# A change to a kernel

A Trainium2 kernel in Tile for eight cores. Each change is traced through the code before it is run; then its result is given, and at the end why.

## The inputs

From the reference program:

~~~python
kernel_name = 'mk_macaron_d1_jaxref_r4_055775'
_drawn_inputs = setup_float32
def setup_float32(seed: int=0):
    np.random.seed(seed)
    _w = jnp.asarray
    def _L0_attn_setup():
        import jax, jax.numpy as jnp
        import numpy as np
        D_MODEL = 256
        D_STATE = 16
        D_CONV = 4
        EXPAND = 2
        D_INNER = D_MODEL * EXPAND
        B_SZ = 2
        SEQ = 1024
        key = jax.random.key(0)
        ks = jax.random.split(key, 11)
        rn = lambda i, shape, scale=1.0: jax.random.normal(ks[i], shape, jnp.float32) * scale
        return {'x': rn(0, (B_SZ, SEQ, D_MODEL)), 'W_in': rn(1, (D_MODEL, D_INNER), D_MODEL ** (-0.5)), 'b_in': rn(2, (D_INNER,), 0.01), 'conv_w': rn(3, (D_INNER, 1, D_CONV), 0.1), 'conv_b': rn(4, (D_INNER,), 0.01), 'A': rn(5, (D_STATE, D_STATE), 0.1), 'Bp': rn(6, (D_STATE,)), 'Cp': rn(7, (D_STATE,)), 'Dp': rn(8, (1,)), 'W_out': rn(9, (D_INNER, D_MODEL), D_INNER ** (-0.5)), 'b_out': rn(10, (D_MODEL,), 0.01)}
    _L0_attn_in = _L0_attn_setup()
    def _L0_ffn_setup():
        import jax, jax.numpy as jnp
        import numpy as np
        B, S, H, F, E = (1, 512, 256, 512, 8)
        def _swiglu(x, wg, wu, wd):
            return jax.nn.silu(x @ wg.T) * (x @ wu.T) @ wd.T
        key = jax.random.key(0)
        ks = jax.random.split(key, 8)
        sc = 1.0 / np.sqrt(H)
        scf = 1.0 / np.sqrt(F)
        return {'hidden_states': jax.random.normal(ks[0], (B, S, H), jnp.float32), 'gate_w': jax.random.normal(ks[1], (E, H), jnp.float32) * sc, 'shared_gate': jax.random.normal(ks[2], (F, H), jnp.float32) * sc, 'shared_up': jax.random.normal(ks[3], (F, H), jnp.float32) * sc, 'shared_down': jax.random.normal(ks[4], (H, F), jnp.float32) * scf, 'r_gate': jax.random.normal(ks[5], (E, F, H), jnp.float32) * sc, 'r_up': jax.random.normal(ks[6], (E, F, H), jnp.float32) * sc, 'r_down': jax.random.normal(ks[7], (E, H, F), jnp.float32) * scf}
    _L0_ffn_in = _L0_ffn_setup()
    _d = {'L0_attn_x': _L0_attn_in['x'], 'L0_attn_W_in': _L0_attn_in['W_in'], 'L0_attn_b_in': _L0_attn_in['b_in'], 'L0_attn_conv_w': _L0_attn_in['conv_w'], 'L0_attn_conv_b': _L0_attn_in['conv_b'], 'L0_attn_A': _L0_attn_in['A'], 'L0_attn_Bp': _L0_attn_in['Bp'], 'L0_attn_Cp': _L0_attn_in['Cp'], 'L0_attn_Dp': _L0_attn_in['Dp'], 'L0_attn_W_out': _L0_attn_in['W_out'], 'L0_attn_b_out': _L0_attn_in['b_out'], 'L0_ffn_gate_w': _L0_ffn_in['gate_w'], 'L0_ffn_shared_gate': _L0_ffn_in['shared_gate'], 'L0_ffn_shared_up': _L0_ffn_in['shared_up'], 'L0_ffn_shared_down': _L0_ffn_in['shared_down'], 'L0_ffn_r_gate': _L0_ffn_in['r_gate'], 'L0_ffn_r_up': _L0_ffn_in['r_up'], 'L0_ffn_r_down': _L0_ffn_in['r_down']}
    _x0 = _d['L0_attn_x']
    _d['L0_attn_x'] = jax.random.normal(jax.random.fold_in(jax.random.key(0), 1), (2, 2048, 256), dtype=_x0.dtype)
    del _x0
    return _d
def setup_float32(seed=0):
    import zlib
    import numpy as np
    out = dict(_drawn_inputs(seed))
    spreads = {}
    factors = {'L0_attn_b_in': 5.005, 'L0_attn_b_out': 4.562}
    for name, (base, spread) in spreads.items():
        noise = np.random.default_rng([zlib.crc32(name.encode()), seed]).standard_normal(out[name].shape)
        drawn = base * np.exp(spread * noise) if base else spread * noise
        out[name] = jnp.asarray(drawn.astype(out[name].dtype))
    for name, factor in factors.items():
        out[name] = (out[name] * factor).astype(out[name].dtype)
    return out
def setup_inputs():
    return {k: jnp.asarray(v).astype(jnp.bfloat16) for k, v in setup_float32(0).items()}
~~~

## The kernel

This version passes the check below. Parts that the changes do not touch are left out, as marked.

~~~python
import numpy as np
from concourse import bass, mybir
from concourse.alu_op_type import AluOpType as ALU
from concourse.libnrt import PhysicalAddress, get_dma_mask_from_physical, logical_to_physical_core_id
F32 = mybir.dt.float32
BF = mybir.dt.bfloat16
F16 = mybir.dt.float16
BF_NP = mybir.dt.np(BF)
ACTF = mybir.ActivationFunctionType
AX = mybir.AxisListType
CAP = 32
def input_shard_spec():
    return {
        "L0_attn_x": ("core_a", ("core_b", "hbm"), None),
    }
def _tables():
    sel = np.zeros((8, 16, 384), BF_NP)
    sel1 = np.zeros((8, 128, 8), np.float32)
    for me in range(8):
        q = me % 4
        for d in (1, 2, 3):
            if q - d >= 0:
# ... lines 23 to 28 left out
    cf = np.zeros((128, 64), np.float32)
# ... lines 30 to 39 left out
    cb[:, 384:416] = np.tile(128.0 * np.arange(8), 4)[None, :]
# ... lines 41 to 48 left out
def kernel(tc, ins, outs):
# ... lines 50 to 59 left out
    scr = nc.dram_tensor("kscr", [128 * 640], BF)
# ... lines 61 to 66 left out
    ):
        def psum(shape, dt=F32):
            return psp.tile(shape, dt, tag="ps", name="ps")
        def psum_t(shape, dt=F32):
            return ptr.tile(shape, dt, tag="ptr", name="ptr")
        def psum_s(shape, dt=F32):
            return pset.tile(shape, dt, tag="pset", name="pset")
        pid = nc.sync.partition_id()
        tab1 = per.tile([128, 256], mybir.dt.uint16, name="tab1")
        nc.scalar.dma_start(tab1[:], t1_d[:, :])
        x0b = per.tile([128, 4, 256], BF, name="x0b")
        nc.sync.dma_start(x0b[:], x[0].rearrange("(i p) d -> p i d", p=128))
        ones1 = per.tile([128, 128], BF, name="ones1")
        nc.gpsimd.memset(ones1[:], 1.0)
        gw = per.tile([8, 256], BF, name="gw")
        nc.scalar.dma_start(gw[:], ins["L0_ffn_gate_w"][:, :])
        nat = {}
        def load_nat(nm, src, p_tiles, free, eng):
            t = per.tile([128, p_tiles, free], BF, name=nm)
            eng.dma_start(t[:], src.rearrange("(t p) f -> p t f", p=128))
            nat[nm] = t
# ... lines 88 to 90 left out
        tab2 = per.tile([128, 672], mybir.dt.uint16, name="tab2")
        nc.sync.dma_start(tab2[:], t2_d[:, :])
        A0 = per.tile([16, 16], BF, name="A0")
        nc.sync.dma_start(A0[:], ins["L0_attn_A"][:, :])
        bc = per.tile([16, 2], BF, name="bc")
        nc.sync.dma_start(bc[:, 0:1], ins["L0_attn_Bp"][:].unsqueeze(1))
        nc.sync.dma_start(bc[:, 1:2], ins["L0_attn_Cp"][:].unsqueeze(1))
        mine = lambda nm: ins[nm][bass.ds(pid, 1)].rearrange("a f d -> (a f) d")
        load_nat("ng", mine("L0_ffn_r_gate"), 4, 256, nc.sync)
        load_nat("nu", mine("L0_ffn_r_up"), 4, 256, nc.sync)
        load_nat("nd", mine("L0_ffn_r_down"), 2, 512, nc.sync)
        load_nat("sd", ins["L0_ffn_shared_down"][:], 2, 512, nc.sync)
        load_nat("win", ins["L0_attn_W_in"][:], 2, 512, nc.sync)
        load_nat("wout", ins["L0_attn_W_out"][:], 4, 256, nc.sync)
        dp = per.tile([1, 512], BF, name="dp")
        nc.gpsimd.memset(dp[:, 1:512], 0.0)
        nc.sync.dma_start(dp[:, 0:1], ins["L0_attn_Dp"][:].unsqueeze(0))
        selt = per.tile([16, 384], BF, name="selt")
        nc.sync.dma_start(selt[:], sel_d[bass.ds(pid, 1)].rearrange("a i f -> (a i) f"))
        sel1t = per.tile([128, 8], F32, name="sel1t")
        nc.sync.dma_start(sel1t[:], sel1_d[bass.ds(pid, 1)].rearrange("a i f -> (a i) f"))
        idf = per.tile([128, 128], F32, name="idf")
        nc.sync.dma_start(idf[:], idf_d[:, :])
        cw = per.tile([128, 4, 4], BF, name="cw")
        nc.sync.dma_start(cw[:], ins["L0_attn_conv_w"][:].rearrange("(t p) o j -> p t (o j)", p=128))
        rows = per.tile([1, 256], BF, name="rows")
        nc.sync.dma_start(rows[:], ins["L0_attn_b_out"][:].unsqueeze(0))
        bor = rows[:]
        boc = per.tile([128, 2], BF, name="boc")
        cb = per.tile([128, 2, 4], BF, name="cb")
# ... lines 121 to 125 left out
        cf = tab1[:, 128:256].bitcast(F32)
# ... lines 127 to 129 left out
        ones_b = cbt[:, 128:256]
# ... lines 131 to 135 left out
        id16f = cf[0:16, 32:48]
        def turn(src, src_tiles, free):
            n = free // 128
            ps = psum_t([128, n, src_tiles * 128], BF)
            for t in range(src_tiles):
                for k in range(n):
                    nc.tensor.transpose(ps[:, k, t * 128:(t + 1) * 128], src[:, t, k * 128:(k + 1) * 128], ident)
            return ps
        def transpose_w(dst, src, src_tiles, free, eng):
            ps = turn(src, src_tiles, free)
            (nc.scalar.copy if eng is nc.scalar else eng.tensor_copy)(dst, ps[:])
        WG = per.tile([128, 2, 512], BF, name="WG")
        WU = per.tile([128, 2, 512], BF, name="WU")
        WD = per.tile([128, 4, 256], BF, name="WD")
        SG = per.tile([128, 2, 512], BF, name="SG")
        SU = per.tile([128, 2, 512], BF, name="SU")
        SD = per.tile([128, 4, 256], BF, name="SD")
        def stats(src, tiles, scale=None):
            n = len(tiles)
            st = wk.tile([128, n, 6], F32, name="st%d" % n)
            mv = wk.tile([128, n, 2], F32, name="mv%d" % n)
            for j, i in enumerate(tiles):
                nc.vector.bn_stats(st[:, j, :], src(i))
            for j in range(n):
                nc.vector.bn_aggr(mv[:, j, :], st[:, j, :])
            ve = wk.tile([128, n], F32, name="ve%d" % n)
            if scale is None:
                nc.vector.tensor_scalar(ve[:], mv[:, :, 1], 1e-5, None, ALU.add)
            else:
                nc.vector.tensor_scalar(ve[:], mv[:, :, 1], scale, 1e-5, ALU.mult, ALU.add)
            rstd = wk.tile([128, n], F32, name="rstd%d" % n)
            nc.gpsimd.tensor_tensor(rstd[:], ve[:], cf[:, 16:16 + n], ALU.pow)
            return mv, rstd
        class Ffn:
            pass
        def ffn_state(tag):
            f = Ffn()
            f.tag = tag
            f.xh = wk.tile([128, 4, 256], BF, name="xh")
            f.xT = wk.tile([128, 2, 512], BF, name="xT")
            f.PT = wk.tile([128, 2, 4, 128], BF, name="PT", bufs=1)
            f.xr = []
            f.me = wk.tile([128, 4, 8], BF, name="me")
            f.sc = []
            f.res = None
            f.oh = []
            return f
        def flip(f, h, pool):
            ps = pool([128, 2, 256], BF)
            for j in range(2):
                for k in range(2):
                    nc.tensor.transpose(ps[:, k, j * 128:(j + 1) * 128], f.xh[:, 2 * h + j, k * 128:(k + 1) * 128], ident)
            return ps
        def flipped(f, h, ps):
            nc.scalar.copy(f.xT[:, :, h * 256:(h + 1) * 256], ps[:])
        def choose(f, tiles, lg):
            n = len(tiles)
            T_ = lambda nm, shape, dt=F32: wk.tile([128, *shape], dt, name="%s%d" % (nm, n))
# ... lines 194 to 206 left out
        def rank_in(n, oh, rk, fresh):
            nc.tensor.matmul(rk, ones_b[0:1, :], e128[:, 0:n * 8], start=fresh, stop=False, skip_group_check=True)
            nc.tensor.matmul(rk, tri, oh[:], start=False, stop=True, skip_group_check=True)
        def place(n, oh, rk):
            t1 = wk.tile([128, n, 8], F32, name="t1%d" % n)
            nc.vector.tensor_mul(t1[:], rk, oh[:])
            pos = wk.tile([128, n], F32, name="pos%d" % n)
            nc.vector.reduce_sum(pos[:], t1[:], AX.X)
            return pos
        def squash(f, mr, n):
            sc = wk.tile([128, n], F32, name="sc%d" % n)
            nc.scalar.activation(sc[:], mr[:], ACTF.Tanh, scale=0.5)
            nc.vector.tensor_scalar(sc[:], sc[:], 0.5, 0.5, ALU.mult, ALU.add)
            f.sc += [sc[:, j:j + 1] for j in range(n)]
            return sc
        def xhat(f, src, i, rstd, nmr, j, act):
            if act:
                nc.scalar.activation(f.xh[:, i, :], src(i), ACTF.Identity, bias=nmr[:, j:j + 1], scale=rstd[:, j:j + 1])
            else:
                nc.vector.tensor_scalar(f.xh[:, i, :], src(i), rstd[:, j:j + 1], nmr[:, j:j + 1], ALU.mult, ALU.add)
        def pick(pos, sc, off):
            P = wk.tile([128, 2, 256], BF, name="P")
            for j in range(2):
                nc.vector.tensor_scalar(P[:, j, :], iota, pos[:, off + j:off + j + 1], sc[:, off + j:off + j + 1], ALU.is_equal, ALU.mult)
            return P
        def gather_rows(f, h, P, pool):
            dps = []
            for k in range(2):
                d = pool([128, 2, 256])
                for j in range(2):
                    nc.tensor.matmul(d[:, j, :], f.xh[:, 2 * h + j, k * 128:(k + 1) * 128], P[:, j, :], start=True, stop=True)
                dps.append(d)
            return dps
        def send_rows(f, h, dps):
            xs = wk.tile([128, 8, 2, 2, 32], BF, name="xs")
            for k in range(2):
                (nc.vector.tensor_copy if k else nc.scalar.copy)(xs[:, :, k], dps[k][:].rearrange("p j (e s) -> p e j s", e=8))
            r = wk.tile([128, 8, 128], BF, name="xr")
            f.xr.append(r)
            with tc.collective(replica_groups=groups, shared_outs=[r[:]], sems=1, stream="x%d" % h) as cc:
                inc = cc.remote_dma_broadcast_einops(r[:], xs[:].rearrange("p e k j s -> p e (k j s)"), remote_sem=cc.sems[0],
                                                     rearrange="R p S f -> S p R f")
                cc.wait_inc(cc.sems[0], inc, acquire=[r[:]])
        def spread(tiles, pos):
            n = len(tiles)
            posb = wk.tile([128, n, 128], F16, name="posb%d" % n)
            nc.scalar.copy(posb[:], pos[:].unsqueeze(2).to_broadcast([128, n, 128]))
            return posb
        def onehots(f, tiles, posb):
            n = len(tiles)
            pb = psum_s([128, n, 128])
            for j in range(n):
                nc.tensor.matmul(pb[:, j, :], posb[:, j, :], ident16, start=True, stop=True)
            for sh in range(2):
                nc.vector.tensor_scalar(f.PT[:, sh, tiles[0]:tiles[-1] + 1, :], pb[:], tg[:, sh:sh + 1], None, ALU.is_equal)
        def past_slots(f, tiles, oh, pos):
            n = len(tiles)
            t2 = wk.tile([128, n, 8], F32, name="t2%d" % n)
            e8 = cbt[:, 256:264].unsqueeze(1).to_broadcast([128, n, 8])
            nc.vector.tensor_tensor(t2[:], pos[:].unsqueeze(2).to_broadcast([128, n, 8]), e8, ALU.subtract)
            nc.vector.scalar_tensor_tensor(f.me[:, tiles[0]:tiles[-1] + 1, :], t2[:], float(CAP), oh[:], ALU.is_ge, ALU.mult)
        def count_past(f):
            cnt = psum_s([1, 32])
            nc.tensor.matmul(cnt[:], ones_b[:, 0:1], f.me[:].rearrange("p i e -> p (i e)"), start=True, stop=True)
            f.flag = per.tile([1, 1], mybir.dt.int32, name="flag" + f.tag)
            with nc.allow_low_precision(reason="a count of at most 512"):
                nc.vector.reduce_sum(f.flag[:], cnt[:], AX.X)
        def overflow(f):
            rv = nc.values_load(f.flag[:], min_val=0, max_val=512, skip_runtime_bounds_check_because="a count of this core's 512 tokens")
            with tc.If(rv > 0):
                xo = per.tile([128, 4, 256], BF, name="xo" + f.tag)
                xoT = per.tile([128, 2, 512], BF, name="xoT" + f.tag)
                ovo = per.tile([128, 4, 256], BF, name="ovo" + f.tag)
# ... lines 280 to 288 left out
                code = per.tile([128, 4], F32, name="code" + f.tag)
                ce = per.tile([128, 4, 8], F32, name="ce" + f.tag)
                e9 = per.tile([128, 8], F32, name="e9" + f.tag)
# ... lines 292 to 295 left out
                with tc.For_i(0, 8, 1) as e:
                    W = {}
                    for nm, src, n, free in (("g", "gate", 4, 256), ("u", "up", 4, 256), ("d", "down", 2, 512)):
                        wn = per.tile([128, n, free], BF, name="on" + nm + f.tag, tag="on" + nm)
                        nc.sync.dma_start(wn[:], ins["L0_ffn_r_" + src][bass.ds(e, 1)].rearrange("a (t p) f -> p (a t) f", p=128))
                        W[nm] = per.tile([128, free // 128, n * 128], BF, name="ot" + nm + f.tag, tag="ot" + nm)
# ... lines 302 to 306 left out
                    ho = per.tile([128, 4, 512], BF, name="ho" + f.tag, tag="ho")
# ... lines 308 to 314 left out
                    for i in range(4):
# ... lines 316 to 318 left out
                        m = per.tile([128, 1], F32, name="om%s%d" % (f.tag, i), tag="om")
# ... lines 320 to 324 left out
        def gated(parts, dst, n, hook=None):
# ... lines 326 to 333 left out
            sg = wk.tile([128, 512], BF, name="sg")
# ... lines 335 to 339 left out
        def w_of(W, fi):
            return lambda k: W[:, k, fi * 128:(fi + 1) * 128]
        def ffn_begin(f):
            f.hs = wk.tile([128, 4, 512], BF, name="hs", bufs=1)
            f.hE = [wk.tile([128, 4, 512], BF, name="hE%d" % h, bufs=1) for h in range(2)]
            f.yr, f.acc, f.sum = {}, {}, {}
        def shared(f, h, pairs=(0, 1), hook=None):
            for pr in pairs:
                parts = [(w_of(SG, fi), w_of(SU, fi), lambda k: f.xT[:, k, h * 256:(h + 1) * 256], slice(a * 256, (a + 1) * 256))
                         for a, fi in enumerate((2 * pr, 2 * pr + 1))]
                gated(parts, f.hs[:, 2 * pr:2 * pr + 2, h * 256:(h + 1) * 256], 2, hook)
        def expert(f, h, fis=range(4), hook=None):
            v = f.xr[h][:].rearrange("p c (k t s) -> p k t c s", k=2, t=4)
            for fi in fis:
                gated([(w_of(WG, fi), w_of(WU, fi), lambda k: v[:, k], slice(0, 512))], f.hE[h][:, fi, :], 1, hook)
        def expert_tile(f, i, pairs=(0, 1)):
            h, j = i // 2, i % 2
            v = f.xr[h][:].rearrange("p c (k t s) -> p k t c s", k=2, t=4)
            for pr in pairs:
                parts = [(w_of(WG, fi), w_of(WU, fi), lambda k: v[:, k, 2 * j:2 * j + 2], slice(a * 256, (a + 1) * 256))
                         for a, fi in enumerate((2 * pr, 2 * pr + 1))]
                gated(parts, f.hE[h][:, 2 * pr:2 * pr + 2, j * 256:(j + 1) * 256], 2)
        def down_tile(f, i):
            h, j = i // 2, i % 2
            ys = wk.tile([128, 2, 256], BF, name="ys%d" % j)
# ... lines 365 to 369 left out
            r = wk.tile([128, 2, 256], BF, name="yr%d" % j)
# ... lines 371 to 374 left out
        def down(f, h, hook=None):
            ys = [wk.tile([128, 2, 256], BF, name="ys%d" % tp) for tp in range(2)]
            for tp in range(2):
                y = psum([128, 2, 256])
                for tt in range(2):
                    t = 2 * tp + tt
                    for fi in range(4):
                        nc.tensor.matmul(y[:, tt, :], f.hE[h][:, fi, t * 128:(t + 1) * 128], WD[:, fi, :], start=fi == 0, stop=fi == 3)
                if hook is not None:
                    hook()
                (nc.vector.tensor_copy if tp else nc.scalar.copy)(ys[tp][:], y[:])
            f.yr[h] = [wk.tile([128, 2, 256], BF, name="yr%d" % tp) for tp in range(2)]
            with tc.collective(replica_groups=groups, shared_outs=[r[:] for r in f.yr[h]], sems=2, stream="y%d" % h) as cc:
                incs = [cc.remote_dma_broadcast_einops(r[:], y[:], remote_sem=sem, rearrange="R (S p) t f -> S (R p) t f")
                        for r, y, sem in zip(f.yr[h], ys, cc.sems)]
                for r, inc, sem in zip(f.yr[h], incs, cc.sems):
                    cc.wait_inc(sem, inc, acquire=[r[:]])
        def shared_down(f, h, apart=False):
            if apart:
                banks = [psum_t([128, 256]), psum_s([128, 256])]
                for j in range(2):
                    f.sum[2 * h + j] = banks[j][:]
            else:
                a = psum_t([128, 2, 256])
                f.acc[h] = a
                for j in range(2):
                    f.sum[2 * h + j] = a[:, j, :]
            for j in range(2):
                i = 2 * h + j
                for fi in range(4):
                    nc.tensor.matmul(f.sum[i], f.hs[:, fi, i * 128:(i + 1) * 128], SD[:, fi, :],
                                     start=fi == 0 and (apart or j == 0), stop=False, skip_group_check=True)
                if f.res is not None:
                    nc.tensor.matmul(f.sum[i], f.res[0], f.res[1][:, i, :], start=False, stop=False, skip_group_check=True)
        def combine(f, i):
            for sh in range(2):
                nc.tensor.matmul(f.sum[i], f.PT[:, sh, i, :], f.yr[i // 2][i % 2][:, sh, :],
                                 start=False, stop=sh == 1, skip_group_check=True)
        f1 = ffn_state("a")
        all4 = [0, 1, 2, 3]
        src0 = lambda i: x0b[:, i, :]
        ET = mybir.EngineType
        order = lambda: tc.manual_schedule(engines={ET.PE, ET.Activation, ET.DVE})
        RL = per.tile([16, 128], F32, name="RL")
        Q = per.tile([16, 128], F32, name="Q")
        RLb = per.tile([16, 516], BF, name="RLb")
        RLl = per.tile([16, 512], BF, name="RLl")
        kb = per.tile([128, 640], BF, name="kb")
        T = per.tile([128, 512], BF, name="T")
        PW = per.tile([128, 4, 48], BF, name="PW")
        Sb = per.tile([128, 515], BF, name="Sb")
        M0 = per.tile([128, 515], BF, name="M0")
        W0 = per.tile([16, 2, 128], BF, name="W0")
        Winc = per.tile([128, 2, 512], BF, name="Winc")
        sel1b = per.tile([128, 4], BF, name="sel1b")
        bo128 = per.tile([128, 256], BF, name="bo128")
        WoG = per.tile([128, 4, 16], BF, name="WoG")
        bog = per.tile([128, 16], BF, name="bog")
        ident2 = per.tile([128, 128], BF, name="ident2")
        cwf = per.tile([128, 4, 6], F32, name="cwf")
        hqb = per.tile([16, 2, 128], BF, name="hqb")
        nc.gpsimd.memset(kb[:, 0:128], 0.0)
        nc.gpsimd.memset(bog[:], 0.0)
        nc.gpsimd.memset(bo128[:], 0.0)
        pw = {}
        def power(a, b):
            np_ = psum_s([16, 32])
            nc.tensor.matmul(np_[:, 0:16], pw[a][:, 16:32], pw[b][:, 0:16], start=True, stop=True)
            nc.tensor.matmul(np_[:, 16:32], pw[b][:, 0:16], pw[a][:, 16:32], start=True, stop=True)
            pw[a + b] = per.tile([16, 32], F32, name="PP%d" % (a + b))
            nc.vector.tensor_copy(pw[a + b][:], np_[:])
        def setup_steps():
            pw[1] = per.tile([16, 32], F32, name="PP1")
            nc.scalar.activation(pw[1][:, 0:16], A0[:], ACTF.Tanh)
            nc.vector.tensor_copy(RL[:, 0:1], bc[:, 1:2])
            nc.vector.tensor_copy(Q[:, 127:128], bc[:, 0:1])
            nc.vector.tensor_copy(cwf[:, :, 0:4], cw[:])
            nc.vector.tensor_copy(cwf[:, :, 4:6], cb[:].rearrange("p two t -> p t two"))
            nc.vector.tensor_copy(sel1b[:, 0:3], sel1t[:, 0:3])
            bpb = per.tile([16, 128], BF, name="bpb")
            nc.vector.tensor_copy(bpb[:], bc[:, 0:1].to_broadcast([16, 128]))
            nc.vector.memset(PW[:], 0.0)
            hm = per.tile([16, 2, 3], F32, name="hm")
            nc.vector.memset(hm[:], 0.0)
            yield
            tps = psum_s([16, 16])
            nc.tensor.matmul(tps[:], pw[1][:, 0:16], id16f, start=True, stop=True)
            nc.vector.tensor_copy(pw[1][:, 16:32], tps[:])
            yield
            for m in (1, 2, 4, 8, 16, 32, 64):
                power(m, m)
                r = psum_s([16, 2, 64])
                nc.tensor.matmul(r[:, 0, 0:m], pw[m][:, 0:16], RL[:, 0:m], start=True, stop=True)
                nc.tensor.matmul(r[:, 1, 0:m], pw[m][:, 16:32], Q[:, 128 - m:128], start=True, stop=True)
                nc.vector.tensor_copy(RL[:, m:2 * m], r[:, 0, 0:m])
                nc.vector.tensor_copy(Q[:, 128 - 2 * m:128 - m], r[:, 1, 0:m])
                yield
            power(128, 128)
            yield
            power(256, 128)
            power(256, 256)
            yield
            rl = psum_s([16, 512])
            nc.tensor.matmul(rl[:, 0:128], id16f, RL[:], start=True, stop=True)
            for m in (128, 256, 384):
                nc.tensor.matmul(rl[:, m:m + 128], pw[m][:, 0:16], RL[:], start=True, stop=True)
            r = psum_s([16, 8])
            nc.tensor.matmul(r[:, 0:1], pw[512][:, 0:16], RL[:, 0:1], start=True, stop=True)
            yield
            nc.scalar.copy(RLb[:, 0:512], rl[:])
            nc.vector.tensor_copy(RLb[:, 512:513], r[:, 0:1])
            nc.vector.tensor_sub(RLl[:], rl[:], RLb[:, 0:512])
            qT = psum_s([128, 4, 16])
            for c in range(4):
                rhs = pw[128 * (3 - c)][:, 16:32] if c < 3 else id16f
                nc.tensor.matmul(qT[:, c, :], Q[:], rhs, start=True, stop=True)
            nc.vector.tensor_copy(PW[:, :, 0:16], qT[:])
            yield
            kps = psum_s([128, 512])
            nc.tensor.matmul(kps[:], bpb[:], RLb[:, 0:512], start=True, stop=False)
            nc.tensor.matmul(kps[:], ones_b[0:1, :], dp[:], start=False, stop=False)
            nc.tensor.matmul(kps[:], bpb[:], RLl[:], start=False, stop=True)
            yield
            nc.scalar.copy(kb[:, 128:640], kps[:])
            nc.sync.dma_start(scr[:].rearrange("(p f) -> p f", p=128), kb[:])
            nc.sync.dma_start(T[:], bass.AP(scr, 128, [[639, 128], [1, 512]]))
            hs3 = per.tile([16, 4], F32, name="hs3")
            r = psum_s([16, 8])
            for c in range(4):
                nc.tensor.matmul(r[:, 0:1], PW[:, c, 0:16], ones_b[:, 0:1], start=c == 0, stop=c == 3)
            nc.vector.tensor_copy(hs3[:, 0:1], r[:, 0:1])
            power(512, 512)
            yield
            pwb = per.tile([16, 3, 16], BF, name="pwb")
# ... lines 509 to 517 left out
            hq = per.tile([16, 2], F32, name="hq")
# ... lines 519 to 535 left out
        step = lambda: next(steps, None)
        def router_out():
# ... lines 538 to 541 left out
            WoT = per.tile([128, 2, 512], BF, name="WoT")
# ... lines 543 to 548 left out
            wgf = per.tile([128, 4, 8], F32, name="wgf")
# ... lines 550 to 555 left out
            bgf = per.tile([1, 8], F32, name="bgf")
# ... lines 557 to 559 left out
        with order():
# ... lines 561 to 564 left out
            for h in range(2):
# ... lines 566 to 570 left out
                if h == 0:
                    gwt = per.tile([128, 2, 8], BF, name="gwt")
# ... lines 573 to 577 left out
            st = wk.tile([128, 4, 6], F32, name="st4")
            mv = wk.tile([128, 4, 2], F32, name="mv4")
            gwf = per.tile([128, 2, 8], F32, name="gwf")
            gwh = per.tile([128, 2, 16], BF, name="gwh")
            nc.vector.bn_stats(st[:, 0, :], src0(0))
            nc.vector.bn_stats(st[:, 1, :], src0(1))
            nc.vector.scalar_tensor_tensor(gwf[:], gms[:].unsqueeze(1).to_broadcast([128, 2, 8]), -1.0 / 256, gwt[:], ALU.mult, ALU.add)
            nc.vector.bn_stats(st[:, 2, :], src0(2))
            nc.vector.tensor_copy(gwh[:, :, 0:8], gwf[:])
            nc.vector.bn_stats(st[:, 3, :], src0(3))
            nc.vector.tensor_sub(gwh[:, :, 8:16], gwf[:], gwh[:, :, 0:8])
            for i in n4:
                nc.vector.bn_aggr(mv[:, i, :], st[:, i, :])
            ve = wk.tile([128, 4], F32, name="ve4")
            nc.vector.tensor_scalar(ve[:], mv[:, :, 1], 1e-5, None, ALU.add)
            rstd = wk.tile([128, 4], F32, name="rstd4")
            nc.gpsimd.tensor_tensor(rstd[:], ve[:], cf[:, 16:20], ALU.pow)
            xr0 = per.tile([128, 2, 512], BF, name="xr0")
            for h in range(2):
                nc.scalar.copy(xr0[:, :, h * 256:(h + 1) * 256], raw[h][:])
            lg = psum_s([128, 4, 16])
            for i in range(4):
                for k in range(2):
                    nc.tensor.matmul(lg[:, i, :], xr0[:, k, i * 128:(i + 1) * 128], gwh[:, k, :], start=k == 0, stop=k == 1)
            sgp = turn(nat["sg"], 4, 256)
            rk = psum_s([128, 4, 8])
            nmr = wk.tile([128, 4], F32, name="nmr4")
            mr = wk.tile([128, 4], F32, name="mr4")
# ... lines 606 to 628 left out
            shared(f1, 0, (0,))
            wgp = turn(nat["ng"], 4, 256)
            nc.scalar.copy(WG[:], wgp[:])
            step()
            shared(f1, 0, (1,))
            nc.vector.tensor_scalar(ident2[:], ident, 2.0, None, ALU.mult)
            f1.res = (ident2[:], x0b)
            wup = turn(nat["nu"], 4, 256)
            nc.scalar.copy(WU[:], wup[:])
            past_slots(f1, *f1.oh[0], pos)
            shared(f1, 1, (0, 1), step)
            count_past(f1)
            expert(f1, 0, [0], step)
            wdp = turn(nat["nd"], 2, 512)
            nc.vector.tensor_copy(WD[:], wdp[:])
            step()
            expert(f1, 0, [1, 2, 3], step)
            wcs = psum_t([128, 512])
            for k in range(2):
                nc.tensor.matmul(wcs[:], ones_b, nat["win"][:, k, :], start=k == 0, stop=k == 1)
            sdp = turn(nat["sd"], 2, 512)
            nc.vector.tensor_copy(SD[:], sdp[:])
            step()
            wcm = per.tile([128, 512], F32, name="wcm")
            nc.scalar.activation(wcm[:], wcs[:], ACTF.Copy, scale=-1.0 / 256)
            for k in range(2):
                nc.gpsimd.tensor_add(Winc[:, k, :], nat["win"][:, k, :], wcm[:])
            expert(f1, 1, [0], step)
            posb = spread(all4, pos)
            down(f1, 0, step)
            expert(f1, 1, [1], step)
            onehots(f1, all4, posb)
            expert(f1, 1, [2, 3], step)
            shared_down(f1, 0)
            step()
            down(f1, 1, step)
            shared_down(f1, 1)
            for _ in steps:
                pass
        overflow(f1)
        nc.gpsimd.tensor_copy(bo128[0:1, :], bor)
        dg = per.tile([128, 4, 6, 128], BF, name="dg")
        for t in range(4):
            for j in (5, 0, 1, 2, 3, 4):
                nc.gpsimd.tensor_scalar(dg[:, t, j, :], ident, cwf[:, t, j:j + 1], None, ALU.mult)
        x1b = wk.tile([128, 4, 256], BF, name="xh")
        xl = per.tile([128, 4, 256], BF, name="xl")
        xT = wk.tile([128, 2, 512], BF, name="xT")
        xlT = per.tile([128, 2, 512], BF, name="xlT")
        U = per.tile([128, 4, 512], BF, name="U")
        Vb = per.tile([128, 2, 48], BF, name="Vb")
        pay = per.tile([16, 2, 512], BF, name="pay")
        E = per.tile([128, 2, 512], BF, name="E")
        zsb = per.tile([128, 4, 515], BF, name="zsb")
        yT = per.tile([128, 4, 512], BF, name="yT")
        x2 = per.tile([128, 4, 256], F32, name="x2")
        f2 = ffn_state("b")
        half = lambda h: slice(2 * h, 2 * h + 2)
        rstds = {}
        zp, ops2 = {}, {}
        def residual(h, first):
            a = f1.acc[h]
            if first == bool(h):
                nc.scalar.activation(x1b[:, half(h), :], a[:], ACTF.Copy, scale=0.5)
            else:
                rstds[h] = stats(lambda i: a[:, i % 2, :], [2 * h, 2 * h + 1], 0.25)[1]
        def weigh(h):
            PWr = wk.tile([128, 2, 48], BF, name="PWr")
            nc.vector.tensor_mul(PWr[:], PW[:, half(h), :], rstds[h][:].unsqueeze(2).to_broadcast([128, 2, 48]))
            for j in range(2):
                for k in range(2):
                    nc.tensor.matmul(V[:, k, :], x1b[:, 2 * h + j, k * 128:(k + 1) * 128], PWr[:, j, :],
                                     start=h + j + k == 0, stop=h + j == 2, skip_group_check=True)
        def flip_res(src, h, pool):
            ps = pool([128, 2, 256], BF)
            for j in range(2):
                for k in range(2):
                    nc.tensor.transpose(ps[:, k, j * 128:(j + 1) * 128], src[:, 2 * h + j, k * 128:(k + 1) * 128], ident)
            return ps
        def up_in(i):
            ups = psum([128, 512])
            for k in range(2):
                nc.tensor.matmul(ups[:], xT[:, k, i * 128:(i + 1) * 128], Winc[:, k, :], start=k == 0, stop=k == 1)
            return ups
        def up_out(i, ups):
            r = rstds[i // 2][:, i % 2:i % 2 + 1]
            if i % 2:
                nc.vector.tensor_scalar(U[:, i, :], ups[:], r, None, ALU.mult)
            else:
                nc.scalar.activation(U[:, i, :], ups[:], ACTF.Copy, scale=r)
        def local(hh, tp):
            z = psum([128, 2, 256])
            zp[hh, tp] = z
            for tt in range(2):
                t = 2 * tp + tt
                for c in range(2 * hh + 2):
                    lo = max(0, c * 128 - hh * 256)
                    d0 = hh * 256 + lo - c * 128
                    nc.tensor.matmul(z[:, tt, lo:256], U[:, c, t * 128:(t + 1) * 128], T[:, d0:d0 + 256 - lo],
                                     start=c == 0 and tt == 0, stop=False, skip_group_check=True)
                nc.tensor.matmul(z[:, tt, :], dg[:, t, 5, :], Sb[:, 3 + hh * 256:259 + hh * 256],
                                 start=False, stop=False, skip_group_check=True)
        def carried(hh):
            hc = slice(3 + hh * 256, 259 + hh * 256)
            for t in range(4):
                nc.tensor.matmul(zp[hh, t // 2][:, t % 2, :], E[:, 0, t * 128:(t + 1) * 128], M0[:, hc], start=False, stop=True, skip_group_check=True)
            for tp in range(2):
                (nc.scalar.copy if tp else nc.vector.tensor_copy)(zsb[:, 2 * tp:2 * tp + 2, hc], zp[hh, tp][:])
        def logits(hh):
            for j in range(2):
                sl = slice((2 * hh + j) * 128, (2 * hh + j + 1) * 128)
                lg = lgrk[:, hh, j]
                for k in range(2):
                    nc.tensor.matmul(lg[:, 0:16], xT[:, k, sl], gwh[:, k, :], start=hh + j + k == 0, stop=False, skip_group_check=True)
                for k in range(2):
                    nc.tensor.matmul(lg[:, 0:8], xlT[:, k, sl], gwh[:, k, 0:8], start=False, stop=False, skip_group_check=True)
                nc.tensor.matmul(lg[:, 0:16], ones_b, bog[:], start=False, stop=False, skip_group_check=True)
        def conv(hh, tp):
            yp = psum([128, 2, 256])
            for tt in range(2):
                t = 2 * tp + tt
                for j in range(4):
                    nc.tensor.matmul(yp[:, tt, :], dg[:, t, j, :], zsb[:, t, hh * 256 + j:hh * 256 + j + 256], start=j == 0, stop=False)
                nc.tensor.matmul(yp[:, tt, :], dg[:, t, 4, :], Sb[:, 3 + hh * 256:259 + hh * 256], start=False, stop=True)
            return yp
        def conv_out(hh, tp, yp):
            nc.scalar.activation(yT[:, 2 * tp:2 * tp + 2, hh * 256:(hh + 1) * 256], yp[:], ACTF.Silu)
        def carry_residual(hh):
            op = psum([128, 2, 256])
            ops2[hh] = op
            for j in range(2):
                i = 2 * hh + j
                nc.tensor.matmul(op[:, j, :], ident, x1b[:, i, :], start=j == 0, stop=False, skip_group_check=True)
                nc.tensor.matmul(op[:, j, :], ident, xl[:, i, :], start=False, stop=False, skip_group_check=True)
                nc.tensor.matmul(op[:, j, :], ones_b, bo128[:], start=False, stop=False, skip_group_check=True)
        def project(hh):
            for j in range(2):
                i = 2 * hh + j
                for t in range(4):
                    nc.tensor.matmul(lgrk[:, hh, j, 0:16], yT[:, t, i * 128:(i + 1) * 128], WoG[:, t, :], start=False, stop=t == 3, skip_group_check=True)
            for j in range(2):
                i = 2 * hh + j
                for t in range(4):
                    nc.tensor.matmul(ops2[hh][:, j, :], yT[:, t, i * 128:(i + 1) * 128], nat["wout"][:, t, :], start=False, stop=t == 3, skip_group_check=True)
        class Front:
            def __init__(r, hh):
                r.hh, r.tiles = hh, [2 * hh, 2 * hh + 1]
            def choose(r):
                r.mx, r.oh = choose(f2, r.tiles, lgrk[:, r.hh, :, 0:16])
            def measure(r):
                op = ops2[r.hh]
                r.mv, r.rstd = stats(lambda i: op[:, i % 2, :], r.tiles)
                nc.scalar.copy(x2[:, half(r.hh), :], op[:])
            def place(r):
                rank_in(2, r.oh, lgrk[:, r.hh, :, 16:24], False)
                r.pos = place(2, r.oh, lgrk[:, r.hh, :, 16:24])
            def normalise(r):
                mr = wk.tile([128, 2], F32, name="mr2")
                nc.vector.tensor_mul(mr[:], r.mx[:], r.rstd[:])
                nmr = wk.tile([128, 2], F32, name="nmr2")
                nc.vector.scalar_tensor_tensor(nmr[:], r.mv[:, :, 0], -1.0, r.rstd[:], ALU.mult, ALU.mult)
                sc = wk.tile([128, 2], F32, name="sc2")
# ... lines 791 to 797 left out
            def pick(r):
                r.P = pick(r.pos, r.sc, 0)
            def send(r):
                send_rows(f2, r.hh, gather_rows(f2, r.hh, r.P, psum_t))
            def flip(r):
                flipped(f2, r.hh, flip(f2, r.hh, psum))
            def spread(r):
                r.posb = spread(r.tiles, r.pos)
            def onehots(r):
                onehots(f2, r.tiles, r.posb)
        with order():
            V = psum_s([128, 2, 48])
# ... lines 810 to 812 left out
            residual(0, True)
            residual(0, False)
            residual(1, False)
            fl1 = flip_res(x1b, 1, psum)
            nc.scalar.copy(xT[:, :, 256:512], fl1[:])
            fl0 = flip_res(x1b, 0, psum)
            nc.scalar.copy(xT[:, :, 0:256], fl0[:])
            sps = psum_s([128, 512])
            for c in range(4):
                nc.tensor.matmul(sps[:, c * 128:512], ones_b, T[:, 0:512 - c * 128], start=c == 0, stop=False, skip_group_check=True)
            nc.tensor.matmul(sps[:], hqb[:, 0, :], RLb[:, 1:513], start=False, stop=True, skip_group_check=True)
            weigh(0)
            u0 = up_in(0)
            nc.scalar.copy(Sb[:, 3:515], sps[:])
            weigh(1)
            nc.vector.tensor_copy(Vb[:], V[:])
            u1 = up_in(1)
            pps = [psum_s([48, 256]) for _ in range(2)]
            for g in range(2):
                for k in range(2):
                    nc.tensor.matmul(pps[g][:], Vb[:, k, :], Winc[:, k, g * 256:(g + 1) * 256], start=k == 0, stop=k == 1)
                for a in range(2):
                    (nc.scalar.copy if g else nc.vector.tensor_copy)(pay[:, a, g * 256:(g + 1) * 256], pps[g][32 * a:32 * a + 16, :])
# ... lines 836 to 919 left out
        fin = per.tile([128, 4, 256], BF, name="fin")
        def emit2(f, i):
            nc.vector.scalar_tensor_tensor(fin[:, i, :], f.sum[i], 0.5, x2[:, i, :], ALU.mult, ALU.add)
        ov = out[:].rearrange("b s d -> (b s) d").rearrange("(r i p) d -> p i r d", r=8, p=128)
        land = [per.tile([128, 8, 256], BF, name="land%d" % i) for i in range(4)]
        def emit_out(tag, tiles, copies):
            with tc.collective(replica_groups=groups, shared_outs=[land[i][:] for i in tiles], sems=len(tiles), stream="out" + tag) as cc:
                for arm in tc.SwitchCoreId([ET.Pool, ET.SP]):
# ... lines 928 to 943 left out
        with order():
# ... lines 945 to 955 left out
            after = per.tile([1, 16], BF, name="after")
# ... lines 957 to 964 left out
~~~

## The check

Each version is built for the chip and then run in the instruction-level simulator with its race detector on. The run must end, and the outputs must be finite and agree with the reference within bounds. A version can fail by a data race, a semaphore race, a deadlock, NaN or inf, wrong values, a read of memory that it has not written, or a refusal by the build. The simulator fills memory that was never written with NaN and refuses most reads of bytes that still belong to an earlier tile. Tile gives a tile its slot at its first write; tiles of one tag take their slots in the order in which the code first writes them, while other ready work may be reordered; a deadlock over slots is found when the kernel is built.

## Change 1, to the kernel above

~~~diff
--- before.py
+++ after.py
@@ -102,9 +102,6 @@
         load_nat("sd", ins["L0_ffn_shared_down"][:], 2, 512, nc.sync)
         load_nat("win", ins["L0_attn_W_in"][:], 2, 512, nc.sync)
         load_nat("wout", ins["L0_attn_W_out"][:], 4, 256, nc.sync)
-        dp = per.tile([1, 512], BF, name="dp")
-        nc.gpsimd.memset(dp[:, 1:512], 0.0)
-        nc.sync.dma_start(dp[:, 0:1], ins["L0_attn_Dp"][:].unsqueeze(0))
         selt = per.tile([16, 384], BF, name="selt")
         nc.sync.dma_start(selt[:], sel_d[bass.ds(pid, 1)].rearrange("a i f -> (a i) f"))
         sel1t = per.tile([128, 8], F32, name="sel1t")
@@ -150,7 +147,7 @@
         SG = per.tile([128, 2, 512], BF, name="SG")
         SU = per.tile([128, 2, 512], BF, name="SU")
         SD = per.tile([128, 4, 256], BF, name="SD")
-        def stats(src, tiles, scale=None):
+        def stats(src, tiles, eps=1e-5):
             n = len(tiles)
             st = wk.tile([128, n, 6], F32, name="st%d" % n)
             mv = wk.tile([128, n, 2], F32, name="mv%d" % n)
@@ -158,13 +155,8 @@
                 nc.vector.bn_stats(st[:, j, :], src(i))
             for j in range(n):
                 nc.vector.bn_aggr(mv[:, j, :], st[:, j, :])
-            ve = wk.tile([128, n], F32, name="ve%d" % n)
-            if scale is None:
-                nc.vector.tensor_scalar(ve[:], mv[:, :, 1], 1e-5, None, ALU.add)
-            else:
-                nc.vector.tensor_scalar(ve[:], mv[:, :, 1], scale, 1e-5, ALU.mult, ALU.add)
             rstd = wk.tile([128, n], F32, name="rstd%d" % n)
-            nc.gpsimd.tensor_tensor(rstd[:], ve[:], cf[:, 16:16 + n], ALU.pow)
+            nc.gpsimd.scalar_tensor_tensor(rstd[:], mv[:, :, 1], eps, cf[:, 16:16 + n], ALU.add, ALU.pow)
             return mv, rstd
         class Ffn:
             pass
@@ -418,7 +410,10 @@
         RL = per.tile([16, 128], F32, name="RL")
         Q = per.tile([16, 128], F32, name="Q")
         RLb = per.tile([16, 516], BF, name="RLb")
-        RLl = per.tile([16, 512], BF, name="RLl")
+        RLl = per.tile([17, 512], BF, name="RLl")
+        pwx = per.tile([16, 4, 32], F32, name="pwx")
+        nc.gpsimd.memset(RLl[:], 0.0)
+        nc.sync.dma_start(RLl[16:17, 0:1], ins["L0_attn_Dp"][:].unsqueeze(0))
         kb = per.tile([128, 640], BF, name="kb")
         T = per.tile([128, 512], BF, name="T")
         PW = per.tile([128, 4, 48], BF, name="PW")
@@ -441,8 +436,8 @@
             np_ = psum_s([16, 32])
             nc.tensor.matmul(np_[:, 0:16], pw[a][:, 16:32], pw[b][:, 0:16], start=True, stop=True)
             nc.tensor.matmul(np_[:, 16:32], pw[b][:, 0:16], pw[a][:, 16:32], start=True, stop=True)
-            pw[a + b] = per.tile([16, 32], F32, name="PP%d" % (a + b))
-            nc.vector.tensor_copy(pw[a + b][:], np_[:])
+            pw[a + b] = pwx[:, 3 - (a + b) // 128, :] if a + b in (128, 256, 384) else per.tile([16, 32], F32, name="PP%d" % (a + b))
+            nc.vector.tensor_copy(pw[a + b][:, 0:32], np_[:])
         def setup_steps():
             pw[1] = per.tile([16, 32], F32, name="PP1")
             nc.scalar.activation(pw[1][:, 0:16], A0[:], ACTF.Tanh)
@@ -451,8 +446,10 @@
             nc.vector.tensor_copy(cwf[:, :, 0:4], cw[:])
             nc.vector.tensor_copy(cwf[:, :, 4:6], cb[:].rearrange("p two t -> p t two"))
             nc.vector.tensor_copy(sel1b[:, 0:3], sel1t[:, 0:3])
-            bpb = per.tile([16, 128], BF, name="bpb")
-            nc.vector.tensor_copy(bpb[:], bc[:, 0:1].to_broadcast([16, 128]))
+            bpb = per.tile([17, 128], BF, name="bpb")
+            nc.vector.memset(bpb[:], 1.0)
+            nc.vector.tensor_copy(bpb[0:16, :], bc[:, 0:1].to_broadcast([16, 128]))
+            nc.vector.tensor_copy(pwx[:, 3, :].rearrange("p (a j) -> p a j", a=2), id16f.unsqueeze(1).to_broadcast([16, 2, 16]))
             nc.vector.memset(PW[:], 0.0)
             hm = per.tile([16, 2, 3], F32, name="hm")
             nc.vector.memset(hm[:], 0.0)
@@ -474,25 +471,22 @@
             power(256, 128)
             power(256, 256)
             yield
-            rl = psum_s([16, 512])
-            nc.tensor.matmul(rl[:, 0:128], id16f, RL[:], start=True, stop=True)
-            for m in (128, 256, 384):
-                nc.tensor.matmul(rl[:, m:m + 128], pw[m][:, 0:16], RL[:], start=True, stop=True)
+            rl = psum_s([128, 128])
+            nc.tensor.matmul(rl[:], pwx[:].rearrange("p b j -> p (b j)"), RL[:], start=True, stop=True)
             r = psum_s([16, 8])
             nc.tensor.matmul(r[:, 0:1], pw[512][:, 0:16], RL[:, 0:1], start=True, stop=True)
             yield
-            nc.scalar.copy(RLb[:, 0:512], rl[:])
+            for m in range(4):
+                nc.scalar.copy(RLb[:, m * 128:(m + 1) * 128], rl[32 * (3 - m):32 * (3 - m) + 16, :])
             nc.vector.tensor_copy(RLb[:, 512:513], r[:, 0:1])
-            nc.vector.tensor_sub(RLl[:], rl[:], RLb[:, 0:512])
+            for m in range(4):
+                nc.vector.tensor_sub(RLl[0:16, m * 128:(m + 1) * 128], rl[32 * (3 - m):32 * (3 - m) + 16, :], RLb[:, m * 128:(m + 1) * 128])
             qT = psum_s([128, 4, 16])
-            for c in range(4):
-                rhs = pw[128 * (3 - c)][:, 16:32] if c < 3 else id16f
-                nc.tensor.matmul(qT[:, c, :], Q[:], rhs, start=True, stop=True)
+            nc.tensor.matmul(qT[:], Q[:], pwx[:, :, 16:32], start=True, stop=True)
             nc.vector.tensor_copy(PW[:, :, 0:16], qT[:])
             yield
             kps = psum_s([128, 512])
-            nc.tensor.matmul(kps[:], bpb[:], RLb[:, 0:512], start=True, stop=False)
-            nc.tensor.matmul(kps[:], ones_b[0:1, :], dp[:], start=False, stop=False)
+            nc.tensor.matmul(kps[:], bpb[0:16, :], RLb[:, 0:512], start=True, stop=False)
             nc.tensor.matmul(kps[:], bpb[:], RLl[:], start=False, stop=True)
             yield
             nc.scalar.copy(kb[:, 128:640], kps[:])
@@ -588,10 +582,8 @@
             nc.vector.tensor_sub(gwh[:, :, 8:16], gwf[:], gwh[:, :, 0:8])
             for i in n4:
                 nc.vector.bn_aggr(mv[:, i, :], st[:, i, :])
-            ve = wk.tile([128, 4], F32, name="ve4")
-            nc.vector.tensor_scalar(ve[:], mv[:, :, 1], 1e-5, None, ALU.add)
             rstd = wk.tile([128, 4], F32, name="rstd4")
-            nc.gpsimd.tensor_tensor(rstd[:], ve[:], cf[:, 16:20], ALU.pow)
+            nc.gpsimd.scalar_tensor_tensor(rstd[:], mv[:, :, 1], 1e-5, cf[:, 16:20], ALU.add, ALU.pow)
             xr0 = per.tile([128, 2, 512], BF, name="xr0")
             for h in range(2):
                 nc.scalar.copy(xr0[:, :, h * 256:(h + 1) * 256], raw[h][:])
@@ -635,14 +627,16 @@
             f1.res = (ident2[:], x0b)
             wup = turn(nat["nu"], 4, 256)
             nc.scalar.copy(WU[:], wup[:])
+            step()
             past_slots(f1, *f1.oh[0], pos)
             shared(f1, 1, (0, 1), step)
-            count_past(f1)
             expert(f1, 0, [0], step)
+            posb = spread(all4, pos)
             wdp = turn(nat["nd"], 2, 512)
             nc.vector.tensor_copy(WD[:], wdp[:])
             step()
             expert(f1, 0, [1, 2, 3], step)
+            onehots(f1, all4, posb)
             wcs = psum_t([128, 512])
             for k in range(2):
                 nc.tensor.matmul(wcs[:], ones_b, nat["win"][:, k, :], start=k == 0, stop=k == 1)
@@ -650,14 +644,15 @@
             nc.vector.tensor_copy(SD[:], sdp[:])
             step()
             wcm = per.tile([128, 512], F32, name="wcm")
-            nc.scalar.activation(wcm[:], wcs[:], ACTF.Copy, scale=-1.0 / 256)
+            wc2 = per.tile([128, 512], F32, name="wc2")
+            nc.scalar.activation(wcm[:], wcs[:], ACTF.Copy, scale=-2.0 / 256)
             for k in range(2):
-                nc.gpsimd.tensor_add(Winc[:, k, :], nat["win"][:, k, :], wcm[:])
+                nc.gpsimd.tensor_add(wc2[:], nat["win"][:, k, :], wcm[:])
+                nc.gpsimd.tensor_add(Winc[:, k, :], nat["win"][:, k, :], wc2[:])
             expert(f1, 1, [0], step)
-            posb = spread(all4, pos)
             down(f1, 0, step)
             expert(f1, 1, [1], step)
-            onehots(f1, all4, posb)
+            count_past(f1)
             expert(f1, 1, [2, 3], step)
             shared_down(f1, 0)
             step()
@@ -691,7 +686,7 @@
             if first == bool(h):
                 nc.scalar.activation(x1b[:, half(h), :], a[:], ACTF.Copy, scale=0.5)
             else:
-                rstds[h] = stats(lambda i: a[:, i % 2, :], [2 * h, 2 * h + 1], 0.25)[1]
+                rstds[h] = stats(lambda i: a[:, i % 2, :], [2 * h, 2 * h + 1], 4e-5)[1]
         def weigh(h):
             PWr = wk.tile([128, 2, 48], BF, name="PWr")
             nc.vector.tensor_mul(PWr[:], PW[:, half(h), :], rstds[h][:].unsqueeze(2).to_broadcast([128, 2, 48]))
@@ -813,14 +808,14 @@
             residual(0, True)
             residual(0, False)
             residual(1, False)
+            sps = psum_s([128, 512])
+            for c in range(4):
+                nc.tensor.matmul(sps[:, c * 128:512], ones_b, T[:, 0:512 - c * 128], start=c == 0, stop=False, skip_group_check=True)
+            nc.tensor.matmul(sps[:], hqb[:, 0, :], RLb[:, 1:513], start=False, stop=True, skip_group_check=True)
             fl1 = flip_res(x1b, 1, psum)
             nc.scalar.copy(xT[:, :, 256:512], fl1[:])
             fl0 = flip_res(x1b, 0, psum)
             nc.scalar.copy(xT[:, :, 0:256], fl0[:])
-            sps = psum_s([128, 512])
-            for c in range(4):
-                nc.tensor.matmul(sps[:, c * 128:512], ones_b, T[:, 0:512 - c * 128], start=c == 0, stop=False, skip_group_check=True)
-            nc.tensor.matmul(sps[:], hqb[:, 0, :], RLb[:, 1:513], start=False, stop=True, skip_group_check=True)
             weigh(0)
             u0 = up_in(0)
             nc.scalar.copy(Sb[:, 3:515], sps[:])
~~~

### Trace

1. Hunks in order.
   - `dp` (tile, memset, DMA) is removed.
   - `stats` takes `eps` in place of `scale`; `ve%d` is gone, and one GpSimd `scalar_tensor_tensor` gives `rstd`.
   - `RLl` grows to 17 partitions, with a memset and a Dp DMA into row 16; `pwx` [16,4,32] F32 is new.
   - `power` puts powers 128, 256 and 384 into `pwx`.
   - `bpb` has 17 rows; `pwx[:, 3]` receives the identity.
   - `rl` becomes [128,128] (tag `pset`) from one matmul, with four copies and four subtractions out of it; `qT` is one matmul; `kps` has two matmuls.
   - The first block's `ve` is removed.
   - A `step()` is added after WU; `spread` and `onehots` move earlier, `count_past` later.
   - `wcm` is doubled; `wc2` is new; `Winc` is built in two adds.
   - `residual` passes 4e-5; `sps` moves before the flips.

2. Scale of the normalisation. The old carried form was `(0.25*var + 1e-5)^p`, with p in `cf[:, 16:16+n]`. That table line is left out; the names and use make it -0.5. Then 0.25*(var + 4e-5) to -0.5 is 2*(var + 4e-5)^-0.5, so the new `rstds` are half the old. Does something restore the two? `wcm` = -2/256 of the column sum, `wc2` = win + wcm, `Winc` = win + wc2 = 2*(win - mean). In `up_out`, `ups` carries `Winc` and is multiplied by `r`: 2 * 1/2. In `weigh`, `PWr` carries the half into `V`, and `pps` multiplies `Vb` by `Winc`. Both printed paths cancel, and powers of two lose nothing in BF. The other `stats` caller, `measure`, gives no scale and gets 1e-5 as before.

3. `wc2` is one tile written twice. For k=0 it is written and read, for k=1 written again, all on GpSimd. Each core touches its own partitions in both instructions, and Tile tracks the write after the read. `wcm` is complete before the first add by a tracked dependency from ScalarE.

4. GpSimd operands of the new `scalar_tensor_tensor`: `mv[:, :, 1]` and `cf` are SBUF, the output is SBUF, and no PSUM is involved. It forms (mv + eps) pow cf, in the order `ALU.add, ALU.pow`. The pow op already ran on that engine as `tensor_tensor`. The Trainium skill does not list this instruction for GpSimd, so some risk of a refusal remains; no printed line shows one. A hidden reader of `ve` in lines 606 to 628 cannot be excluded; the printed uses are all replaced.

5. `RLl` rows. GpSimd zeroes all 17 partitions, then the sync DMA writes `RLl[16:17, 0:1]`, ordered by the overlap. Later `tensor_sub` fills rows 0 to 15, columns 0 to 511 in four pieces. Row 16 is thus Dp, 0, 0, and so on. `bpb` is set to 1.0 over 17 rows and then rows 0 to 15 are overwritten with `bc`, so row 16 stays one. The product `bpb.T @ RLl` gives the low part plus Dp in column 0 for every output partition, exactly the removed `ones_b[0:1, :]` × `dp`. Both operands have 17 partitions starting at 0. No engine instruction starts at partition 16; only the DMA does.

6. `pwx` slots. Sum 128 (from m=64) goes to block 2, 256 to block 1, 384 to block 0; 512 stays a tile. The m=1 trip makes `PP2`, a tile. `pw[128]` is now an AP of shape [16,32], and the printed uses slice it as `[:, 16:32]` or `[:, 0:16]`, which suits either kind. Block 3 takes `id16f` broadcast to [16,2,16] in the first segment. Are all 128 columns written before the `rl` matmul? 384 is produced by `power(256, 128)` in the segment before it: yes.

7. `rl` by hand. Output row 32b+j comes from column 32b+j of flattened `pwx`. m=0 reads rows 96..111 (block 3, identity), m=1 rows 64..79 (128), m=2 rows 32..47 (256), m=3 rows 0..15 (384). Each is the old `pw[m*128][:, 0:16].T @ RL`. Reading PSUM at start 32 into SBUF start 0 already occurs for `pay` on both engines; 96 is also a quadrant start. The subtraction has inputs in different quadrants, but one is PSUM and one SBUF; the Trainium skill's page on VectorE ties the hang and refusal to two SBUF inputs, and only one PSUM tensor is read. ScalarE and VectorE read the same bank here; Tile serialises same-bank pairs.

8. `qT`: moving operand `pwx[:, :, 16:32]` is [16,4,16], output [128,4,16]. c=0 takes block 0 = 384, c=1 256, c=2 128, c=3 identity, matching the old `128 * (3 - c)`. One `start=True` matmul of 64 columns overwrites all it names.

9. `pset` slots under the moved code. `rl` and `r` stay live across one yield, between segments 12 and 13; `kps` across one, between 14 and 15. With an unseen count A of earlier steps, and assuming one hook call per `gated`, the new order has `onehots` after A+9 steps (WG 1, WU 2, shared 4, expert 5, step 6, experts 9). Only if A = 3 and the pool has two slots would `pb` sit behind `rl` and `r`, whose ACT and DVE readers come later in the manual order. Pool sizes and the earlier steps are left out, as is `gated`. `count_past` now comes after A+14, past segment 12 for any A. This remains a conditional deadlock, not one the printed lines establish.

10. Moved reads. `spread` uses `pos`, already read by `past_slots`; `onehots` needs `posb`, written by ScalarE just earlier, and fills `PT` before any `combine`. `count_past` still follows `past_slots` and precedes `overflow(f1)`, which loads `flag`.

11. `sps` now precedes the flips. It reads `T`, `hqb` and `RLb[:, 1:513]`, all from steps drained by `for _ in steps: pass`; column 512 is written from `r`. Its first write still precedes that of `V` in `weigh(0)`, so the order of these two tiles in the tag is unchanged, and its release at the `Sb` copy still precedes `pps`. The flips draw from `psum`, a different tag.

12. Space: `wc2` adds 2 KiB a partition and `pwx` 512 bytes, while `dp` frees 1 KiB and three small power tiles and the `ve` tiles go. The total cannot be formed, and the growth is small.

13. Weighing: the algebra cancels, and each new row and block has a writer before its reader. The riskiest new access is the `rl` matmul over all of `pwx`, closed by `power(256, 128)` and the `id16f` copy into block 3. The residual risks are the slot order around the earlier `onehots` and the GpSimd instruction's acceptance, neither shown to fail. The forecast is that the version passes.

Verdict before the run: it passes the check (chance of passing: 80 in 100).

### Result

The version was refused by the build.

~~~text
ValueError: I-228: Engine Pool is invalid for TensorScalarPtr instruction. Must be DVE. A scalar_tensor_tensor runs only on the Vector engine (DVE), and the compiler refuses the program. Use nc.vector.scalar_tensor_tensor
~~~

## Trying a fix

Step 4 left the acceptance of this instruction open; the message settles it. The build refuses I-228, a TensorScalarPtr instruction on engine Pool: `scalar_tensor_tensor` runs only on DVE. Change 1 puts `nc.gpsimd.scalar_tensor_tensor` at two places, in `stats` with `eps` and in the first ordered block with 1e-5. The message has no line number, so both need mending. Each needs (variance + epsilon) raised to the entries of `cf`. The form that the earlier kernel built adds on VectorE into `ve` and leaves the pow to GpSimd `tensor_tensor`. Moving the whole instruction to VectorE, as the message suggests, would rest on `ALU.pow` there, which no printed line uses. The argument `eps`, the 4e-5 and the doubled `Winc` stay.

~~~diff
--- before.py
+++ after.py
@@ -157,5 +157,7 @@
                 nc.vector.bn_aggr(mv[:, j, :], st[:, j, :])
             rstd = wk.tile([128, n], F32, name="rstd%d" % n)
-            nc.gpsimd.scalar_tensor_tensor(rstd[:], mv[:, :, 1], eps, cf[:, 16:16 + n], ALU.add, ALU.pow)
+            ve = wk.tile([128, n], F32, name="ve%d" % n)
+            nc.vector.tensor_scalar(ve[:], mv[:, :, 1], eps, None, ALU.add)
+            nc.gpsimd.tensor_tensor(rstd[:], ve[:], cf[:, 16:16 + n], ALU.pow)
             return mv, rstd
         class Ffn:
@@ -584,5 +586,7 @@
                 nc.vector.bn_aggr(mv[:, i, :], st[:, i, :])
             rstd = wk.tile([128, 4], F32, name="rstd4")
-            nc.gpsimd.scalar_tensor_tensor(rstd[:], mv[:, :, 1], 1e-5, cf[:, 16:20], ALU.add, ALU.pow)
+            ve = wk.tile([128, 4], F32, name="ve4")
+            nc.vector.tensor_scalar(ve[:], mv[:, :, 1], 1e-5, None, ALU.add)
+            nc.gpsimd.tensor_tensor(rstd[:], ve[:], cf[:, 16:20], ALU.pow)
             xr0 = per.tile([128, 2, 512], BF, name="xr0")
             for h in range(2):
~~~

No `scalar_tensor_tensor` is left on GpSimd in the printed lines, and both instructions of the pair were accepted before. The new `ve` tiles hold 8 or 16 bytes of data a partition and return to their former tags, each written and read once in order. What the refusal may have hidden is the rest of change 1: the `pset` order around the earlier `onehots`, the total with `wc2`, and the partition-offset reads of `rl`. None is shown to fail, so a pass is expected. Chance of passing: 82 in 100.

The patched version passed the check.

The run confirms that the pair builds at both places and that the rest of change 1 passes with it, the earlier `onehots`, `pwx` and the doubled `Winc` included; the patched version was not run on a chip. The patch cures the fault. It gives up the fusion: `ve` and its VectorE add return. `ALU.pow` on VectorE stays untested. No other printed line needs mending.

## Why change 1 failed

The engine alone decides here: `scalar_tensor_tensor` is a VectorE instruction, whatever its shapes, its ALU ops or the order of events. The rule comes from the build's refusal. Before the change these lines were protected by the split into two instructions: VectorE added the epsilon into `ve`, and GpSimd took only the two-tensor power. The halved `rstds` and the doubled `Winc` were consistent algebra and no part of the fault.

On a chip. The build refuses this version, so no program exists and nothing reaches a chip.

The trace in hindsight. Step 4 stood on the faulty line and let it through. It said "The pow op already ran on that engine as `tensor_tensor`" and so carried the legality of the ALU op over to a different instruction. It saw the risk of a refusal, and still let the call pass with "no printed line shows one". Step 13 then named the `rl` matmul as the riskiest new access and forecast a pass; that matmul builds and passes in the patched version, and the GpSimd call was what the build refused.

The printed code gave a strong hint: every other printed `scalar_tensor_tensor`, in `past_slots`, for `gwf`, in `normalise` and in `emit2`, is on `nc.vector`. The old `stats` also did its scalar add on VectorE and handed GpSimd only the power. The Trainium skill's VectorE page names `scalar_tensor_tensor` among that engine's instructions.

The cancellation in step 2 holds on recount. The slot deadlock that step 9 left conditional did not happen: the patched version keeps the earlier `onehots` and builds.

To carry over. When a change fuses instructions into one, or moves one to another engine, check that the resulting instruction itself is accepted on that engine. On GpSimd, an ALU op that already runs on that engine inside `tensor_tensor` does not show that `scalar_tensor_tensor` may.
